# A change to a kernel

A Trainium2 kernel in Tile. Each change is traced through the code before it is run; then its result is given, and at the end why.

## The inputs

The reference program's inputs, by name, type and shape:

~~~text
L0_attn_u: float32 [4, 1024, 128]
L0_attn_A_log: float32 [128, 16]
L0_attn_W_x: float32 [96, 128]
L0_attn_W_dt: float32 [128, 64]
L0_attn_b_dt: float32 [128]
L0_attn_D_param: float32 [128]
L0_ffn_w_router: float32 [8, 128]
L0_ffn_w_up: float32 [8, 512, 128]
L0_ffn_b_up: float32 [8, 512]
L0_ffn_w_down: float32 [8, 128, 512]
L0_ffn_b_down: float32 [8, 128]
L1_attn_w_lin: float32 [496, 128]
L1_ffn_Wqkv: float32 [6, 128, 3072]
L1_ffn_q_scale: float32 [6, 64]
L1_ffn_k_scale: float32 [6, 64]
L1_ffn_Wo: float32 [6, 1024, 128]
L1_ffn_ln_g: float32 [6, 128]
L1_ffn_ln_b: float32 [6, 128]
L1_ffn_W1: float32 [6, 128, 682]
L1_ffn_b1: float32 [6, 682]
L1_ffn_W2: float32 [6, 341, 128]
L1_ffn_b2: float32 [6, 128]
~~~

## The kernel

This version passes the check below. Parts that the changes do not touch are left out, as marked.

~~~python
from contextlib import ExitStack
import numpy as np
import concourse.bass as bass
import concourse.tile as tile
from concourse import mybir
# ... lines 6 to 11 stand in the diff
PSUM = bass.MemoryType.PSUM
P = 128
NB, SEQ, D = 4, 1024, 128
NT = NB * SEQ
NTILE = NT // P
TPB = SEQ // P
BLK = 512
NBLK = NT // BLK
STATE, RANK = 16, 64
NEXP, UP = 8, 512
NUC = UP // P
# ... lines 23 to 33 stand in the diff
    return bass.AP(base.tensor, base.offset, [list(base.ap[0]), [1, n_outer], [1, n_inner]])
@with_exitstack
def sandwich(ctx: ExitStack, tc: tile.TileContext, io: dict, out: bass.AP, stages=(1, 2, 3, 4)):
    nc = tc.nc
# ... lines 38 to 52 stand in the diff
        return ps1.tile([P, 512], F32, tag="ps1", name=name)
    def banks(name):
        return ps2.tile([P, 2, 512], F32, tag="ps2", name=name)
    def layernorm(dst, src, n):
        st = small.tile([P, n, 6], F32, tag="st", name="st")
        mv = small.tile([P, n, 2], F32, tag="mv", name="mv")
        rs = small.tile([P, n], F32, tag="rs", name="rs")
        for g in range(n):
# ... lines 61 to 67 stand in the diff
            )
    def transpose4(name, pieces):
        ps = bank(name)
        v = ps.rearrange("p (g f) -> p g f", g=4)
        for g, piece in enumerate(pieces):
            p, m = piece.shape
            nc.tensor.transpose(v[:m, g, :p], piece, ident[:p, :p])
        return v
    def outer_norm_T(pool, dst, name):
        for blk in range(NBLK):
            xn = pool.tile([P, 4, D], F32, tag="xn", name=f"{name}_xn")
            layernorm(xn, x[:, 4 * blk : 4 * blk + 4, :], 4)
            ps = transpose4(f"{name}_T", [xn[:, g, :] for g in range(4)])
            nc.scalar.copy(dst(blk), ps.rearrange("p g f -> p (g f)"))
    def add_normed(pool, blk, yT, name):
        ps = transpose4(f"{name}_b", [yT[:, g * P : (g + 1) * P] for g in range(4)])
        yn = pool.tile([P, 4, D], F32, tag="xn", name=f"{name}_yn")
        layernorm(yn, ps, 4)
        xs = x[:, 4 * blk : 4 * blk + 4, :]
        nc.gpsimd.tensor_tensor(out=xs, in0=xs, in1=yn, op=ALU.add)
    if 1 in stages:
        mamba(tc, io, banks, bank, outer_norm_T, add_normed)
    if 2 in stages:
# ... lines 91 to 100 stand in the diff
    with tc.tile_pool(name="m1", bufs=1) as one, tc.tile_pool(name="m2", bufs=2) as two, tc.tile_pool(
        name="m3", bufs=3
    ) as three:
        wx = one.tile([P, RANK + 2 * STATE], F32, name="wx")
        wdt = one.tile([RANK, D], F32, name="wdt")
        bdt = one.tile([P, 1], F32, name="bdt")
        dpar = one.tile([P, 1], F32, name="dpar")
        a_neg = one.tile([P, STATE], F32, name="a_neg")
        for t, k in ((wx, "W_xT"), (wdt, "W_dtT"), (bdt, "b_dt"), (dpar, "D_param"), (a_neg, "A_log")):
            dma(out=t, in_=io[k])
        nc.scalar.activation(a_neg, a_neg, AF.Exp)
        nc.vector.tensor_scalar(a_neg, a_neg, -1.0, None, ALU.mult)
        wrep = one.tile([P, 2 * STATE, P], F32, name="wrep")
        nc.vector.tensor_copy(wrep, wx[:, RANK:, None].to_broadcast([P, 2 * STATE, P]))
        uT = one.tile([P, NT], F32, name="uT")
        dt = one.tile([P, NT], F32, name="dt")
        ex = one.tile([P, NT], F32, name="ex")
        outer_norm_T(two, lambda blk: uT[:, blk * BLK : (blk + 1) * BLK], "m")
        for blk in range(NBLK):
            sl = slice(blk * BLK, (blk + 1) * BLK)
            pr = bank("pr")
            nc.tensor.matmul(pr[:RANK, :], wx[:, :RANK], uT[:, sl], start=True, stop=True)
            dtr = two.tile([RANK, BLK], F32, name="dtr")
            nc.scalar.copy(dtr, pr[:RANK, :])
            pz = bank("pz")
            nc.tensor.matmul(pz, wdt, dtr, start=True, stop=True)
            za = two.tile([P, BLK], F32, name="za")
            nc.scalar.activation(za, pz, AF.Abs, bias=bdt)
            nc.scalar.activation(ex[:, sl], za, AF.Exp, scale=-1.0)
            nc.vector.tensor_scalar(dt[:, sl], pz, bdt, 0.0, ALU.add, ALU.max)
        for b in range(NB):
            sl = slice(b * SEQ, (b + 1) * SEQ)
            w = two.tile([P, SEQ], F32, name="w")
            lw = two.tile([P, SEQ], F32, name="lw")
            nc.vector.tensor_scalar(w, ex[:, sl], 1.0, None, ALU.add)
            nc.scalar.activation(lw, w, AF.Ln)
            nc.vector.scalar_tensor_tensor(w, w, -1.0, ex[:, sl], ALU.add, ALU.subtract)
            nc.gpsimd.tensor_tensor(out=lw, in0=lw, in1=w, op=ALU.subtract)
            nc.gpsimd.tensor_tensor(out=dt[:, sl], in0=dt[:, sl], in1=lw, op=ALU.add)
        for b in range(NB):
            sl = slice(b * SEQ, (b + 1) * SEQ)
            dtu = two.tile([P, SEQ], F32, name="dtu")
            nc.gpsimd.tensor_tensor(out=dtu, in0=dt[:, sl], in1=uT[:, sl], op=ALU.mult)
            y = two.tile([P, SEQ], F32, name="y")
            def spread(n, name):
                ps = banks(name)
                for j in range(2):
                    nc.tensor.matmul(
                        ps[:, j, :],
                        wrep[:, n, :],
                        uT[:, b * SEQ + j * BLK : b * SEQ + (j + 1) * BLK],
# ... lines 152 to 154 left out
                return ps.rearrange("p j f -> p (j f)")
            for n in range(STATE):
                ab = three.tile([P, SEQ], F32, name="ab")
                nc.scalar.activation(ab, dt[:, sl], AF.Exp, scale=a_neg[:, n : n + 1])
                h = three.tile([P, SEQ], F32, name="h")
                db = three.tile([P, SEQ], F32, name="db")
                nc.vector.tensor_tensor(out=db, in0=spread(n, "bsel"), in1=dtu, op=ALU.mult)
                nc.vector.tensor_tensor_scan(h, ab, db, 0.0, ALU.mult, ALU.add)
                hc = y if n == 0 else db
                nc.vector.tensor_tensor(out=hc, in0=spread(STATE + n, "csel"), in1=h, op=ALU.mult)
                if n:
                    nc.gpsimd.tensor_tensor(out=y, in0=y, in1=hc, op=ALU.add)
            nc.vector.scalar_tensor_tensor(y, uT[:, sl], dpar, y, ALU.mult, ALU.add)
            for j in range(2):
                add_normed(two, 2 * b + j, y[:, j * BLK : (j + 1) * BLK], "m")
def moe(tc, io, banks, bank, outer_norm_T, add_normed, transpose4, ident):
    nc = tc.nc
    dma = nc.sync.dma_start
    with tc.tile_pool(name="e1", bufs=1) as one, tc.tile_pool(name="e2", bufs=2) as two, tc.tile_pool(
        name="e3", bufs=4
    ) as four:
        wr = one.tile([P, NEXP], F32, name="wr")
        bup = one.tile([P, NEXP, NUC], F32, name="bup")
        bdn = one.tile([NEXP, D], F32, name="bdn")
        wup = one.tile([P, NEXP, UP], F32, name="wup")
        wdn = one.tile([P, NEXP, NUC, D], F32, name="wdn")
        for t, k in ((wr, "w_rT"), (bup, "b_upT"), (bdn, "b_dn")):
            dma(out=t, in_=io[k])
        for e in range(NEXP):
            dma(out=wup[:, e, :], in_=io["w_upT"][:, e, :])
            dma(out=wdn[:, e, :, :], in_=io["w_dnT"][:, e, :, :])
        xT = one.tile([P, NT], F32, name="xT")
        outer_norm_T(two, lambda blk: xT[:, blk * BLK : (blk + 1) * BLK], "e")
        pl = bank("pl")[:, : NTILE * NEXP].rearrange("p (t e) -> p t e", e=NEXP)
        for t in range(NTILE):
            nc.tensor.matmul(pl[:, t, :], xT[:, t * P : (t + 1) * P], wr, start=True, stop=True)
        lg = one.tile([P, NTILE, NEXP], F32, name="lg")
        nc.vector.tensor_copy(lg, pl)
        rank = one.tile([P, NEXP], F32, name="rank")
        for e in range(NEXP):
            nc.gpsimd.memset(rank[:, e : e + 1], float(NEXP - e))
        full = [P, NTILE, NEXP]
        gates = one.tile(full, F32, name="gates")
        top = one.tile([P, 2, NTILE], F32, name="top")
        best = one.tile([P, NTILE], F32, name="best")
        hot = [one.tile(full, F32, name=f"hot{i}") for i in range(2)]
        for i in range(2):
            nc.vector.tensor_reduce(out=top[:, i, :], in_=lg, op=ALU.max, axis=AX.X)
            nc.vector.tensor_tensor(
                out=hot[i], in0=lg, in1=top[:, i, :, None].to_broadcast(full), op=ALU.is_equal
            )
            nc.vector.tensor_tensor(
                out=hot[i], in0=hot[i], in1=rank[:, None, :].to_broadcast(full), op=ALU.mult
# ... lines 208 to 221 left out
        nc.vector.tensor_tensor(out=ed, in0=top[:, 1, :], in1=top[:, 0, :], op=ALU.subtract)
        nc.scalar.activation(ed, ed, AF.Exp)
        nc.vector.tensor_scalar(best, ed, 1.0, None, ALU.add)
        nc.vector.reciprocal(wgt[:, 0, :], best)
        nc.vector.tensor_tensor(out=wgt[:, 1, :], in0=ed, in1=wgt[:, 0, :], op=ALU.mult)
        for i in range(2):
            nc.vector.tensor_tensor(
                out=hot[i], in0=hot[i], in1=wgt[:, i, :, None].to_broadcast(full), op=ALU.mult
            )
        nc.vector.tensor_tensor(out=gates, in0=hot[0], in1=hot[1], op=ALU.add)
        gT = one.tile([NEXP, NT], F32, name="gT")
        for q in range(NBLK):
            ps = transpose4("gTp", [gates[:, 4 * q + g, :] for g in range(4)])
            nc.scalar.copy(
                gT[:, q * BLK : (q + 1) * BLK], ps[:NEXP].rearrange("p g f -> p (g f)")
            )
        sel = one.tile([NEXP, NEXP, P], F32, name="sel")
        nc.vector.tensor_copy(sel, ident[:NEXP, :NEXP, None].to_broadcast([NEXP, NEXP, P]))
        for blk in range(NBLK):
            sl = slice(blk * BLK, (blk + 1) * BLK)
            py = banks("py")[:, 0, :]
            nc.tensor.matmul(py, bdn, gT[:, sl], start=True, stop=False)
            def down(e, uc, hg):
                last = e == NEXP - 1 and uc == NUC - 1
                nc.tensor.matmul(py, wdn[:, e, uc, :], hg, start=False, stop=last)
            waiting = []
            for e in range(NEXP):
                pg = bank("pg")
                nc.tensor.matmul(pg, sel[:, e, :], gT[:, sl], start=True, stop=True)
                gb = two.tile([P, BLK], F32, name="gb")
                nc.scalar.copy(gb, pg)
                for uc in range(NUC):
                    pu = bank("pu")
                    nc.tensor.matmul(
                        pu, wup[:, e, uc * P : (uc + 1) * P], xT[:, sl], start=True, stop=True
                    )
                    hg = four.tile([P, BLK], F32, name="hg")
                    nc.scalar.activation(hg, pu, AF.Gelu, bias=bup[:, e, uc : uc + 1])
                    nc.vector.tensor_tensor(out=hg, in0=hg, in1=gb, op=ALU.mult)
                    waiting.append((e, uc, hg))
                    if len(waiting) > 2:
                        down(*waiting.pop(0))
            for w in waiting:
                down(*w)
            yT = two.tile([P, BLK], F32, name="yT")
            nc.scalar.copy(yT, py)
            add_normed(two, blk, yT, "e")
def dynconv(tc, io, banks, bank, outer_norm_T, add_normed, ident):
    nc = tc.nc
    dma = nc.sync.dma_start
    with tc.tile_pool(name="c1", bufs=1) as one, tc.tile_pool(name="c2", bufs=2) as two:
        wl = one.tile([P, CH * CK], F32, name="wl")
        dma(out=wl, in_=io["w_linT"])
        row = PADL + SEQ
        xp = one.tile([P, NB, row], F32, name="xp")
        nc.gpsimd.memset(xp[:, :, :PADL], 0.0)
        outer_norm_T(
            two,
            lambda blk: xp[:, blk // 2, PADL + (blk % 2) * BLK : PADL + (blk % 2 + 1) * BLK],
            "c",
        )
        for blk in range(NBLK):
            b = blk // 2
            yT = two.tile([P, BLK], F32, name="yT")
            for g in range(4):
                t0 = (blk % 2) * BLK + g * P
                pw = bank("pw")
                nc.tensor.matmul(
                    pw[:, : CH * CK], xp[:, b, PADL + t0 : PADL + t0 + P], wl, start=True, stop=True
                )
                pv = pw[:, : CH * CK].rearrange("p (h k) -> p h k", k=CK)
                mx = two.tile([P, CH], F32, name="mx")
                nc.vector.tensor_reduce(out=mx, in_=pv, op=ALU.max, axis=AX.X)
                ew = two.tile([P, CH, CK], F32, name="ew")
                nc.vector.tensor_tensor(
                    out=ew, in0=pv, in1=mx[:, :, None].to_broadcast([P, CH, CK]), op=ALU.subtract
                )
                nc.scalar.activation(ew, ew, AF.Exp)
                sm = two.tile([P, CH], F32, name="sm")
                nc.vector.tensor_reduce(out=sm, in_=ew, op=ALU.add, axis=AX.X)
                nc.vector.reciprocal(sm, sm)
                nc.vector.tensor_tensor(
                    out=ew, in0=ew, in1=sm[:, :, None].to_broadcast([P, CH, CK]), op=ALU.mult
                )
                wr = two.tile([P, CK, CH, CR], F32, name="wr")
                for r in range(CR):
                    eng = nc.gpsimd if r % 4 == 0 else nc.scalar
                    copy = eng.tensor_copy if r % 4 == 0 else eng.copy
                    copy(wr[:, :, :, r], ew.rearrange("p h k -> p k h"))
                pr = two.tile([P, CK, P], F32, name="pr")
                for k0 in range(0, CK, 8):
                    n = min(8, CK - k0)
                    pb = banks("pb").rearrange("p j (k f) -> p (j k) f", f=P)
                    for k in range(n):
                        nc.tensor.transpose(
                            pb[:, k, :], wr[:, k0 + k].rearrange("p h r -> p (h r)"), ident
                        )
                    nc.vector.tensor_tensor(
                        out=pr[:, k0 : k0 + n, :],
                        in0=pb[:, :n, :],
                        in1=window(xp[:, b, :], t0 + k0, n, P),
                        op=ALU.mult,
                    )
                nc.vector.tensor_reduce(
                    out=yT[:, g * P : (g + 1) * P],
                    in_=pr.rearrange("p k f -> p f k"),
                    op=ALU.add,
# ... lines 329 to 584 stand in the diff
    inv_freq = (f(1.0) / f(10000.0) ** (half / f(DH))).astype(f)
    t = np.arange(SEQ, dtype=f)
    fr = t[:, None] * inv_freq[None, :]
    base = (half + f(0.4 * DH)) / f(1.4 * DH)
    sc = base[None, :] ** ((t - f(SEQ // 2)) / f(WIN // 2))[:, None]
    cos, sin = np.cos(fr), np.sin(fr)
    rows = []
    for s in (f(8.0) * sc, f(1.0) / sc):
        rows.append(np.concatenate([cos * s, cos * s], -1))
        rows.append(np.concatenate([-sin * s, sin * s], -1))
# ... lines 595 to 605 stand in the diff
    swap = lambda a: np.concatenate([a[:, DH // 2 :], a[:, : DH // 2]], -1)
    return {
        "u": c(i["L0_attn_u"]),
        "A_log": c(i["L0_attn_A_log"]),
        "W_xT": c(i["L0_attn_W_x"].T),
        "W_dtT": c(i["L0_attn_W_dt"].T),
        "b_dt": c(i["L0_attn_b_dt"][:, None]),
        "D_param": c(i["L0_attn_D_param"][:, None]),
        "w_rT": c(i["L0_ffn_w_router"].T),
        "w_upT": c(i["L0_ffn_w_up"].transpose(2, 0, 1)),
        "b_upT": c(i["L0_ffn_b_up"].reshape(NEXP, NUC, P).transpose(2, 0, 1)),
# ... lines 617 to 623 stand in the diff
        "ln_bT": c(i["L1_ffn_ln_b"].T),
        "W1": c(i["L1_ffn_W1"]),
        "b1T": c(i["L1_ffn_b1"].T),
        "W2": c(i["L1_ffn_W2"]),
        "b2T": c(i["L1_ffn_b2"].T),
        "rot": rotary(),
        "mask": band(),
    }
def kernel(**inputs):
    import concourse.bacc as bacc
    from concourse.bass_utils import run_bass_kernel_spmd
    nc = bacc.Bacc("TRN2", target_bir_lowering=False, num_devices=1)
    given = layouts({k: np.asarray(v) for k, v in inputs.items()})
    arrays = {f"in_{k}": a for k, a in given.items()}
    io = {
        k: nc.dram_tensor(f"in_{k}", a.shape, mybir.dt.from_np(a.dtype), kind="ExternalInput").ap()
        for k, a in given.items()
    }
    out = nc.dram_tensor("out_0", (NB, SEQ, D), F32, kind="ExternalOutput").ap()
    with tile.TileContext(nc) as tc:
        sandwich(tc, io, out)
    r = run_bass_kernel_spmd(nc, [arrays], core_ids=[0])
    return r.results[0]["out_0"]
~~~

## The check

Each version is built for the chip and then run in the instruction-level simulator with its race detector on. The run must end, and the outputs must be finite and agree with the reference within bounds. A version can fail by a data race, a semaphore race, a deadlock, NaN or inf, wrong values, a read of memory that it has not written, or a refusal by the build. The simulator fills memory that was never written with NaN and refuses most reads of bytes that still belong to an earlier tile. Tile gives a tile its slot at its first write; tiles of one tag take their slots in the order in which the code first writes them, while other ready work may be reordered; a deadlock over slots is found when the kernel is built.

## Change 1, to the kernel above

~~~diff
--- before.py
+++ after.py
@@ -6,6 +6,7 @@
 from concourse.masks import make_identity
 from concourse._compat import with_exitstack
 F32 = mybir.dt.float32
+BF16 = mybir.dt.bfloat16
 AF = mybir.ActivationFunctionType
 ALU = mybir.AluOpType
 AX = mybir.AxisListType
@@ -23,11 +24,11 @@
 CH, CK, CR = 16, 31, 8
 PADL = CK - 1
 DEPTH, HEADS, DH, WIN = 6, 16, 64, 32
+PRE = 3 * WIN
 INNER = HEADS * DH
 DI = 341
-KC = 96
 EPS = 1e-5
-BIG = 3.0e38
+BIG = 1.0e30
 DI_CHUNKS = [(0, 128), (128, 128), (256, 85)]
 def window(ap, first, n_outer, n_inner):
     base = ap[:, first : first + 1]
@@ -38,15 +39,18 @@
     dma = nc.sync.dma_start
     const = ctx.enter_context(tc.tile_pool(name="const", bufs=1))
     small = ctx.enter_context(tc.tile_pool(name="small", bufs=4))
-    ps1 = ctx.enter_context(tc.tile_pool(name="ps1", bufs=4, space=PSUM))
-    ps2 = ctx.enter_context(tc.tile_pool(name="ps2", bufs=2, space=PSUM))
+    front = ctx.enter_context(ExitStack())
+    ps1 = front.enter_context(tc.tile_pool(name="ps1", bufs=4, space=PSUM))
+    ps2 = front.enter_context(tc.tile_pool(name="ps2", bufs=2, space=PSUM))
     ident = const.tile([P, P], F32, name="ident")
     make_identity(nc, ident)
-    mhalf = const.tile([P, HEADS], F32, name="mhalf")
+    mhalf = const.tile([P, 2, HEADS], F32, name="mhalf")
     nc.gpsimd.memset(mhalf, -0.5)
-    x = const.tile([P, NTILE, D], F32, name="x")
+    x = front.enter_context(tc.tile_pool(name="xp", bufs=1)).tile([P, NTILE, D], F32, name="x")
     xin = io["u"].rearrange("b (t p) d -> p (b t) d", p=P)
     xout = out.rearrange("b (t p) d -> p (b t) d", p=P)
+    dram = ctx.enter_context(tc.tile_pool(name="dram", bufs=1, space=bass.MemoryType.DRAM))
+    kept = [dram.tile([P, 4, D], F32, name=f"kept{blk}") for blk in range(NBLK)]
     for b in range(NB):
         dma(out=x[:, b * TPB : (b + 1) * TPB, :], in_=xin[:, b * TPB : (b + 1) * TPB, :])
     def bank(name):
@@ -61,7 +65,7 @@
             nc.vector.bn_stats(out=st[:, g, :], in_=src[:, g, :])
             nc.vector.bn_aggr(out=mv[:, g, :], in_=st[:, g, :])
         nc.vector.tensor_scalar(rs, mv[:, :, 1], EPS, None, ALU.add)
-        nc.gpsimd.tensor_tensor(out=rs, in0=rs, in1=mhalf[:, :n], op=ALU.pow)
+        nc.gpsimd.tensor_tensor(out=rs, in0=rs, in1=mhalf[:, 0, :n], op=ALU.pow)
         for g in range(n):
             nc.vector.tensor_scalar(
                 dst[:, g, :], src[:, g, :], mv[:, g, 0:1], rs[:, g : g + 1], ALU.subtract, ALU.mult
@@ -91,10 +95,10 @@
         moe(tc, io, banks, bank, outer_norm_T, add_normed, transpose4, ident)
     if 3 in stages:
         dynconv(tc, io, banks, bank, outer_norm_T, add_normed, ident)
-    if 4 in stages:
-        transformer(tc, io, banks, bank, outer_norm_T, add_normed, transpose4, layernorm, small, mhalf)
-    for b in range(NB):
-        dma(out=xout[:, b * TPB : (b + 1) * TPB, :], in_=x[:, b * TPB : (b + 1) * TPB, :])
+    for blk in range(NBLK):
+        dma(out=kept[blk], in_=x[:, 4 * blk : 4 * blk + 4, :])
+    front.close()
+    transformer(tc, io, small, ident, mhalf, kept, xout, layernorm)
 def mamba(tc, io, banks, bank, outer_norm_T, add_normed):
     nc = tc.nc
     dma = nc.sync.dma_start
@@ -329,256 +333,336 @@
                     axis=AX.X,
                 )
             add_normed(two, blk, yT, "c")
-def transformer(tc, io, banks, bank, outer_norm_T, add_normed, transpose4, layernorm, small, mhalf):
+def transformer(tc, io, small, ident, mhalf, kept, xout, layernorm):
     nc = tc.nc
     dma = nc.sync.dma_start
-    with tc.tile_pool(name="t1", bufs=1) as one, tc.tile_pool(name="t2", bufs=2) as two:
-        hT = one.tile([P, NB, SEQ], F32, name="hT")
-        outer_norm_T(two, lambda blk: hT[:, blk // 2, (blk % 2) * BLK : (blk % 2 + 1) * BLK], "t")
-        tab = one.tile([P, 4, TPB, DH], F32, name="tab")
-        scl = one.tile([P, DEPTH, 4, DH], F32, name="scl")
-        mask = one.tile([P, 2, KC], F32, name="mask")
+    HALF = P // 2
+    with tc.tile_pool(name="t1", bufs=1) as one, tc.tile_pool(name="t2", bufs=2) as two, tc.tile_pool(
+        name="t3", bufs=3
+    ) as three, tc.tile_pool(name="q1", bufs=2, space=PSUM) as q1, tc.tile_pool(
+        name="q2", bufs=3, space=PSUM
+    ) as q2:
+        def bank(name):
+            return q1.tile([P, 512], F32, tag="q1", name=name)
+        def banks(name):
+            return q2.tile([P, 2, 512], F32, tag="q2", name=name)
+        COLS = PRE + SEQ + 2 * WIN + 2
+        hs = [one.tile([P, NB, COLS], F32, name=f"hs{k}") for k in range(2)]
+        for k in range(2):
+            nc.gpsimd.memset(hs[k][:, :, : PRE + 1], 0.0)
+            nc.gpsimd.memset(hs[k][:, :, PRE + SEQ :], 0.0)
+        def halves(k, b, c0, n):
+            return [
+                (slice(0, HALF), hs[k][:HALF, b, PRE + c0 : PRE + c0 + n]),
+                (slice(HALF, P), hs[k][HALF:, b, PRE + c0 + 1 : PRE + c0 + 1 + n]),
+            ]
+        mask = one.tile([P, 2, 64], BF16, name="mask")
+        identb = one.tile([P, P], BF16, name="identb")
+        nc.vector.tensor_copy(identb, ident)
         lng = one.tile([P, DEPTH], F32, name="lng")
         lnb = one.tile([P, DEPTH], F32, name="lnb")
         b1 = one.tile([P, 2, 3, DEPTH], F32, name="b1")
         b2 = one.tile([P, DEPTH], F32, name="b2")
-        for t, k in ((tab, "rot"), (mask, "mask"), (lng, "ln_gT"), (lnb, "ln_bT"), (b2, "b2T")):
+        maskf = one.tile([P, 2, 64], F32, name="maskf")
+        for t, k in ((maskf, "mask"), (lng, "ln_gT"), (lnb, "ln_bT"), (b2, "b2T")):
             dma(out=t, in_=io[k])
-        dma(
-            out=scl.rearrange("p l s d -> p (l s d)"),
-            in_=io["qk_scale"].rearrange("l s d -> (l s d)").partition_broadcast(P),
-        )
+        nc.vector.tensor_copy(mask, maskf)
         for g in range(2):
             for k, (c0, m) in enumerate(DI_CHUNKS):
                 dma(out=b1[:m, g, k, :], in_=io["b1T"][g * DI + c0 : g * DI + c0 + m, :])
+        def transpose4(name, pieces):
+            ps = bank(name)
+            v = ps.rearrange("p (g f) -> p g f", g=4)
+            for g, piece in enumerate(pieces):
+                nc.tensor.transpose(v[:, g, :], piece, ident)
+            return v
+        for blk in range(NBLK):
+            xn = two.tile([P, 4, D], F32, tag="xn", name="t_xn")
+            xs = two.tile([P, 4, D], F32, tag="ge", name="t_x")
+            dma(out=xs, in_=kept[blk])
+            layernorm(xn, xs, 4)
+            ps = transpose4("t_T", [xn[:, g, :] for g in range(4)])
+            flat = ps.rearrange("p g f -> p (g f)")
+            for rows, dst in halves(0, blk // 2, (blk % 2) * BLK, BLK):
+                nc.scalar.copy(dst, flat[rows])
         def weights(l):
-            wqkv = two.tile([P, 3 * INNER], F32, tag="wqkv", name=f"wqkv{l}")
-            wo = two.tile([P, INNER // P, D], F32, tag="wo", name=f"wo{l}")
+            wqk = two.tile([P, 2 * INNER], F32, tag="wqk", name=f"wqk{l}")
+            wvwo = two.tile([P, 2, INNER // P, D], F32, tag="zT", name=f"wvwo{l}")
+            wv, wo = wvwo[:, 0], wvwo[:, 1]
+            wvo = two.tile([P, 2, INNER // P, D], F32, tag="wvo", name=f"wvo{l}")
             w1 = two.tile([P, 2 * DI], F32, tag="w1", name=f"w1_{l}")
             w2 = two.tile([P, 3, D], F32, tag="w2", name=f"w2_{l}")
-            for s in range(3):
+            for s in range(2):
                 dma(
-                    out=wqkv[:, s * INNER : (s + 1) * INNER],
+                    out=wqk[:, s * INNER : (s + 1) * INNER],
                     in_=io["Wqkv"][l, :, s * INNER : (s + 1) * INNER],
                 )
+            dma(out=wv, in_=io["WvT"][l])
             dma(out=wo, in_=io["Wo"][l].rearrange("(k p) d -> p k d", p=P))
             dma(out=w1, in_=io["W1"][l])
             dma(out=w2[:, :2, :], in_=io["W2"][l, : 2 * P].rearrange("(k p) d -> p k d", p=P))
             dma(out=w2[: DI - 2 * P, 2, :], in_=io["W2"][l, 2 * P :])
+            for j in range(2):
+                ps = banks("vo")
+                for a in range(4):
+                    for e in range(2):
+                        rows = slice(e * 64, (e + 1) * 64)
+                        nc.tensor.matmul(
+                            ps[:, e, a * P : (a + 1) * P],
+                            wv[rows, 4 * j + a, :],
+                            wo[rows, 4 * j + a, :],
+                            start=True,
+                            stop=True,
+                        )
+                nc.scalar.copy(
+                    wvo[:, :, 4 * j : 4 * j + 4, :].rearrange("p e a d -> p e (a d)"), ps
+                )
             rot = two.tile([P, 4, TPB, DH], F32, tag="rot", name=f"rot{l}")
+            scl = two.tile([P, 4, DH], F32, tag="scl", name=f"scl{l}")
+            dma(out=rot, in_=io["rot"])
+            dma(
+                out=scl.rearrange("p s d -> p (s d)"),
+                in_=io["qk_scale"][l].rearrange("s d -> (s d)").partition_broadcast(P),
+            )
             for s in range(4):
                 nc.gpsimd.tensor_tensor(
                     out=rot[:, s],
-                    in0=tab[:, s],
-                    in1=scl[:, l, s, None, :].to_broadcast([P, TPB, DH]),
+                    in0=rot[:, s],
+                    in1=scl[:, s, None, :].to_broadcast([P, TPB, DH]),
                     op=ALU.mult,
                 )
-            return wqkv, wo, w1, w2, rot
-        def shifted(b):
-            xs = two.tile([P, WIN + SEQ], F32, tag="xs", name="xs")
-            half = P // 2
-            nc.gpsimd.memset(xs[:, : WIN + 1], 0.0)
-            nc.scalar.copy(xs[:half, WIN:], hT[:half, b, :])
-            nc.gpsimd.tensor_copy(xs[half:, WIN + 1 :], hT[half:, b, : SEQ - 1])
-            return xs
-        def project(xs, t, w):
-            wqkv, rot = w[0], w[4]
-            lhs = xs[:, WIN + t * P : WIN + (t + 1) * P]
+            return wqk, wvo, w1, w2, rot
+        full = [P, HEADS, DH]
+        half = [P, HEADS, DH // 2]
+        def project(b, t, w):
+            wqk, rot = w[0], w[4]
+            lhs = hs[0][:, b, PRE + t * P : PRE + (t + 1) * P]
             rs = []
+            ss = small.tile([P, 2, HEADS], F32, tag="ss", name="ss")
             for s in range(2):
                 ps = banks("qk")
                 for j in range(2):
                     nc.tensor.matmul(
                         ps[:, j, :],
                         lhs,
-                        wqkv[:, s * INNER + j * 512 : s * INNER + (j + 1) * 512],
+                        wqk[:, s * INNER + j * 512 : s * INNER + (j + 1) * 512],
                         start=True,
                         stop=True,
                     )
                 pv = ps.rearrange("p j (h d) -> p (j h) d", d=DH)
-                sq = two.tile([P, HEADS, DH], F32, tag="sq", name="sq")
+                sq = two.tile(full, F32, tag="sq", name="sq")
                 nc.scalar.activation(sq, pv, AF.Square)
-                ss = small.tile([P, HEADS], F32, tag="ss", name="ss")
-                nc.vector.tensor_reduce(out=ss, in_=sq, op=ALU.add, axis=AX.X)
-                nc.vector.tensor_scalar(ss, ss, 1e-24, None, ALU.max)
-                nc.gpsimd.tensor_tensor(out=ss, in0=ss, in1=mhalf, op=ALU.pow)
-                r = two.tile([P, HEADS, DH], F32, tag="r", name="r")
-                full = [P, HEADS, DH]
-                half = [P, HEADS, DH // 2]
+                nc.vector.tensor_reduce(out=ss[:, s, :], in_=sq, op=ALU.add, axis=AX.X)
+                r = two.tile(full, F32, tag=f"r{s}", name="r")
+                rb = two.tile(full, F32, tag="rb", name="rb")
                 cos, sin = rot[:, 2 * s, t, None, :], rot[:, 2 * s + 1, t, None, :]
                 nc.vector.tensor_tensor(out=r, in0=pv, in1=cos.to_broadcast(full), op=ALU.mult)
                 for lo, hi in ((0, DH // 2), (DH // 2, 0)):
                     nc.vector.tensor_tensor(
-                        out=sq[:, :, lo : lo + DH // 2],
+                        out=rb[:, :, lo : lo + DH // 2],
                         in0=pv[:, :, hi : hi + DH // 2],
                         in1=sin[:, :, lo : lo + DH // 2].to_broadcast(half),
                         op=ALU.mult,
                     )
-                nc.vector.tensor_tensor(out=r, in0=r, in1=sq, op=ALU.add)
+                nc.gpsimd.tensor_tensor(out=r, in0=r, in1=rb, op=ALU.add)
+                rs.append(r)
+            nc.vector.tensor_scalar(ss, ss, 1e-24, None, ALU.max)
+            nc.gpsimd.tensor_tensor(out=ss, in0=ss, in1=mhalf, op=ALU.pow)
+            for s in range(2):
                 nc.gpsimd.tensor_tensor(
-                    out=r, in0=r, in1=ss[:, :, None].to_broadcast(full), op=ALU.mult
-                )
-                rs.append(r)
-            v = two.tile([KC, 2, INNER], F32, tag="v", name="v")
-            for c in range(2):
-                for j in range(2):
-                    pv = bank("pv")
-                    nc.tensor.matmul(
-                        pv[:KC, :],
-                        xs[:, t * P + c * 64 : t * P + c * 64 + KC],
-                        wqkv[:, 2 * INNER + j * 512 : 2 * INNER + (j + 1) * 512],
-                        start=True,
-                        stop=True,
-                    )
-                    nc.scalar.copy(v[:, c, j * 512 : (j + 1) * 512], pv[:KC, :])
-            return rs, v
+                    out=rs[s], in0=rs[s], in1=ss[:, s, :, None].to_broadcast(full), op=ALU.mult
+                )
+            return rs
         def turn(rs, prev_k):
             qT = two.tile([P, 8, P], F32, tag="qT", name="qT")
             kT = two.tile([P, 8, WIN + P], F32, tag="kT", name="kT")
             for r, dst in zip(rs, (qT, kT[:, :, WIN:])):
                 rp = r.rearrange("p (a e) d -> p a (e d)", e=2)
-                for j in range(2):
-                    pt = transpose4("qkT", [rp[:, 4 * j + g, :] for g in range(4)])
-                    nc.scalar.copy(dst[:, 4 * j : 4 * j + 4, :], pt)
+                pt = banks("qkT").rearrange("p j (a f) -> p (j a) f", f=P)
+                for a in range(8):
+                    nc.tensor.transpose(pt[:, a, :], rp[:, a, :], ident)
+                nc.scalar.copy(dst, pt)
             if prev_k is None:
                 nc.gpsimd.memset(kT[:, :, :WIN], 0.0)
             else:
                 nc.gpsimd.tensor_copy(kT[:, :, :WIN], prev_k[:, :, P:])
             return qT, kT
         def scores(t, qT, kT):
-            ats = []
-            for g in range(2):
-                ps = banks("sim")
-                sv = ps[:, :, : 4 * KC].rearrange("p e (a k) -> p e a k", k=KC)
-                for a in range(4):
+            ps = banks("sim")
+            sv = ps.rearrange("p e (a k) -> p e a k", k=2 * WIN)
+            m = mask[:, 0 if t == 0 else 1, None, :].to_broadcast([P, 8, 2 * WIN])
+            for e in range(2):
+                nc.tensor.matmul(sv[:, e], identb, m, start=True, stop=False, skip_group_check=True)
+            for a in range(8):
+                for c in range(4):
                     for e in range(2):
-                        for c in range(2):
-                            nc.tensor.matmul(
-                                sv[c * 64 : (c + 1) * 64, e, a, :],
-                                qT[e * 64 : (e + 1) * 64, 4 * g + a, c * 64 : (c + 1) * 64],
-                                kT[e * 64 : (e + 1) * 64, 4 * g + a, c * 64 : c * 64 + KC],
-                                start=True,
-                                stop=True,
-                            )
-                full = [P, 8, KC]
-                at = two.tile(full, F32, tag="at", name="at", bufs=3)
-                m = mask[:, 0 if t == 0 else 1, None, :]
-                for e in range(2):
-                    nc.vector.tensor_tensor(
-                        out=at[:, 4 * e : 4 * e + 4, :],
-                        in0=sv[:, e],
-                        in1=m.to_broadcast([P, 4, KC]),
-                        op=ALU.min,
-                    )
-                mx = small.tile([P, 8], F32, tag="mx", name="mx")
-                nc.vector.tensor_reduce(out=mx, in_=at, op=ALU.max, axis=AX.X)
-                nc.vector.tensor_tensor(
-                    out=at, in0=at, in1=mx[:, :, None].to_broadcast(full), op=ALU.subtract
-                )
-                nc.scalar.activation(at, at, AF.Exp)
-                sm = small.tile([P, 8], F32, tag="sm", name="sm")
-                nc.vector.tensor_reduce(out=sm, in_=at, op=ALU.add, axis=AX.X)
-                nc.vector.reciprocal(sm, sm)
-                nc.gpsimd.tensor_tensor(
-                    out=at, in0=at, in1=sm[:, :, None].to_broadcast(full), op=ALU.mult
-                )
-                ats.append(at)
-            return ats
-        def mix(b, t, w, ats, v):
-            wo = w[1]
-            oT = two.tile([P, 8, P], F32, tag="oT", name="oT")
-            for g in range(2):
-                aT = two.tile([KC, 8, P], F32, tag="aT", name="aT")
-                for e in range(2):
-                    pt = transpose4("aTp", [ats[g][:, 4 * e + a, :] for a in range(4)])
-                    nc.scalar.copy(aT[:, 4 * e : 4 * e + 4, :], pt[:KC])
-                po = bank("po").rearrange("p (a i) -> p a i", i=P)
-                for a in range(4):
+                        rows = slice(e * 64, (e + 1) * 64)
+                        cols = slice(c * WIN, (c + 1) * WIN)
+                        nc.tensor.matmul(
+                            sv[cols, e, a, :],
+                            qT[rows, a, cols],
+                            kT[rows, a, c * WIN : (c + 2) * WIN],
+                            start=False,
+                            stop=True,
+                            skip_group_check=True,
+                        )
+            mx = small.tile([P, 2, 8], F32, tag="mx", name="mx")
+            nc.vector.tensor_reduce(
+                out=mx.rearrange("p e a -> p (e a)"),
+                in_=ps.rearrange("p e (a k) -> p (e a) k", k=2 * WIN),
+                op=ALU.max,
+                axis=AX.X,
+            )
+            at = three.tile([P, 8, 2, 2 * WIN], F32, tag="at", name="at")
+            nc.vector.tensor_tensor(
+                out=at.rearrange("p a e k -> p e a k"),
+                in0=sv,
+                in1=mx[:, :, :, None].to_broadcast([P, 2, 8, 2 * WIN]),
+                op=ALU.subtract,
+            )
+            av = at.rearrange("p a e k -> p (a e) k")
+            nc.scalar.activation(av, av, AF.Exp)
+            sm = small.tile([P, HEADS], F32, tag="sm", name="sm")
+            nc.vector.tensor_reduce(out=sm, in_=av, op=ALU.add, axis=AX.X)
+            nc.vector.reciprocal(sm, sm)
+            nc.gpsimd.tensor_tensor(
+                out=av, in0=av, in1=sm[:, :, None].to_broadcast([P, HEADS, 2 * WIN]), op=ALU.mult
+            )
+            return at
+        def windows(b, t, chunks):
+            px = bank("px").rearrange("p (c f) -> p c f", f=P)
+            for i, c in enumerate(chunks):
+                c0 = PRE + t * P + (c - 1) * WIN
+                nc.tensor.transpose(px[:, i, :], hs[0][:, b, c0 : c0 + P], ident)
+            xw = three.tile([P, 4, P], F32, tag="xw", name="xw")
+            n = len(chunks)
+            nc.scalar.copy(xw[:, 4 - n :, :], px[:, :n, :])
+            return xw
+        def mix(b, t, w, at, before):
+            wvo = w[1]
+            xw = windows(b, t, range(4))
+            if before is None:
+                before = windows(b, t, (-2, -1))
+            pt = banks("aTp").rearrange("p j (a f) -> p (j a) f", f=P)
+            for a in range(8):
+                nc.tensor.transpose(pt[:, a, :], at[:, a].rearrange("p e k -> p (e k)"), ident)
+            aT = two.tile([P, 8, P], F32, tag="aT", name="aT")
+            nc.scalar.copy(aT, pt)
+            zT = two.tile([P, 2, 4, 8, WIN], F32, tag="zT", name="zT")
+            for j in range(2):
+                pz = banks("z").rearrange("p e (c a q) -> p e c a q", c=2, a=8)
+                for i in range(2):
+                    c = 2 * j + i
                     for e in range(2):
-                        head = 8 * g + 2 * a + e
-                        for c in range(2):
-                            nc.tensor.matmul(
-                                po[e * 64 : (e + 1) * 64, a, c * 64 : (c + 1) * 64],
-                                v[:, c, head * DH : (head + 1) * DH],
-                                aT[:, 4 * e + a, c * 64 : (c + 1) * 64],
-                                start=True,
-                                stop=True,
-                            )
-                nc.scalar.copy(oT[:, 4 * g : 4 * g + 4, :], po)
+                        rows = slice(e * 64, (e + 1) * 64)
+                        nc.tensor.matmul(
+                            pz[:, e, i],
+                            (xw if e == 0 else xw if c > 1 else before)[rows, (c + 2 * e) % 4, :],
+                            aT[rows, :, c * WIN : (c + 1) * WIN],
+                            start=True,
+                            stop=True,
+                        )
+                nc.scalar.copy(
+                    zT[:, :, 2 * j : 2 * j + 2].rearrange("p e c a q -> p e (c a q)"),
+                    pz.rearrange("p e c a q -> p e (c a q)"),
+                )
             py = bank("py")
             for a in range(8):
-                nc.tensor.matmul(py[:, :P], wo[:, a, :], oT[:, a, :], start=a == 0, stop=a == 7)
-            dst = hT[:, b, t * P : (t + 1) * P]
-            nc.vector.tensor_tensor(out=dst, in0=py[:, :P], in1=dst, op=ALU.add)
-        def attention(b, w, between):
-            xs = shifted(b)
-            rs, v = project(xs, 0, w)
-            qT, kT = turn(rs, None)
-            for t in range(TPB):
-                ats = scores(t, qT, kT)
-                this_v = v
-                if t + 1 < TPB:
-                    rs, v = project(xs, t + 1, w)
-                mix(b, t, w, ats, this_v)
-                next(between, None)
-                if t + 1 < TPB:
-                    qT, kT = turn(rs, kT)
-        def feedforward(b, l, w):
+                for e in range(2):
+                    nc.tensor.matmul(
+                        py[:, :P],
+                        wvo[:, e, a, :],
+                        zT[:, e, :, a, :],
+                        start=a + e == 0,
+                        stop=a + e == 8,
+                    )
+            for (rows, src), (_, dst) in zip(halves(0, b, t * P, P), halves(1, b, t * P, P)):
+                nc.vector.tensor_tensor(out=dst, in0=py[rows, :P], in1=src, op=ALU.add)
+            return xw
+        def feedforward(b, j, l, w):
             w1, w2 = w[2], w[3]
-            xs = shifted(b)
-            xns = []
-            for j in range(2):
-                c0 = WIN + j * BLK
-                ps = transpose4("fT", [xs[:, c0 + g * P : c0 + (g + 1) * P] for g in range(4)])
-                xn = two.tile([P, 4, D], F32, tag="xn", name="fxn")
-                layernorm(xn, ps, 4)
-                xns.append(xn)
-                yield
-            for j in range(2):
-                pt = transpose4("fB", [xns[j][:, g, :] for g in range(4)])
-                xT = two.tile([P, BLK], F32, tag="xT", name="fxT")
-                nc.scalar.activation(
-                    xT,
-                    pt.rearrange("p g f -> p (g f)"),
-                    AF.Identity,
-                    bias=lnb[:, l : l + 1],
-                    scale=lng[:, l : l + 1],
-                )
-                prods = []
-                for k, (u0, m) in enumerate(DI_CHUNKS):
-                    pg = bank("pg")
-                    nc.tensor.matmul(pg[:m], w1[:, DI + u0 : DI + u0 + m], xT, start=True, stop=True)
-                    ge = two.tile([P, BLK], F32, tag="ge", name="ge")
-                    nc.scalar.activation(ge[:m], pg[:m], AF.Gelu, bias=b1[:m, 1, k, l : l + 1])
-                    pa = bank("pa")
-                    nc.tensor.matmul(pa[:m], w1[:, u0 : u0 + m], xT, start=True, stop=True)
-                    pd = two.tile([P, BLK], F32, tag="pd", name="pd", bufs=3)
-                    nc.vector.scalar_tensor_tensor(
-                        pd[:m], pa[:m], b1[:m, 0, k, l : l + 1], ge[:m], ALU.add, ALU.mult
-                    )
-                    prods.append(pd)
-                yield
-                py = bank("fy")
-                for k, (u0, m) in enumerate(DI_CHUNKS):
-                    nc.tensor.matmul(py, w2[:m, k, :], prods[k][:m], start=k == 0, stop=k == 2)
-                dst = hT[:, b, j * BLK : (j + 1) * BLK]
-                nc.vector.scalar_tensor_tensor(dst, py, b2[:, l : l + 1], dst, ALU.add, ALU.add)
-        w = weights(0)
-        between = iter(())
-        for l in range(DEPTH):
-            ahead = None
-            for b in range(NB):
-                attention(b, w, between)
-                for _ in between:
-                    pass
-                if b == 0 and l + 1 < DEPTH:
-                    ahead = weights(l + 1)
-                between = feedforward(b, l, w)
-            w = ahead
-        for _ in between:
-            pass
+            c0 = PRE + j * BLK
+            ps = transpose4("fT", [hs[1][:, b, c0 + g * P : c0 + (g + 1) * P] for g in range(4)])
+            xn = two.tile([P, 4, D], F32, tag="xn", name="fxn")
+            layernorm(xn, ps, 4)
+            yield
+            pt = transpose4("fB", [xn[:, g, :] for g in range(4)])
+            xT = two.tile([P, BLK], F32, tag="xT", name="fxT")
+            nc.scalar.activation(
+                xT,
+                pt.rearrange("p g f -> p (g f)"),
+                AF.Identity,
+                bias=lnb[:, l : l + 1],
+                scale=lng[:, l : l + 1],
+            )
+            prods = []
+            for k, (u0, m) in enumerate(DI_CHUNKS):
+                pg = bank("pg")
+                nc.tensor.matmul(pg[:m], w1[:, DI + u0 : DI + u0 + m], xT, start=True, stop=True)
+                ge = two.tile([P, BLK], F32, tag="ge", name="ge")
+                nc.scalar.activation(ge[:m], pg[:m], AF.Gelu, bias=b1[:m, 1, k, l : l + 1])
+                pa = bank("pa")
+                nc.tensor.matmul(pa[:m], w1[:, u0 : u0 + m], xT, start=True, stop=True)
+                pd = two.tile([P, BLK], F32, tag="pd", name="pd", bufs=3)
+                nc.vector.scalar_tensor_tensor(
+                    pd[:m], pa[:m], b1[:m, 0, k, l : l + 1], ge[:m], ALU.add, ALU.mult
+                )
+                prods.append(pd)
+            yield
+            py = bank("fy")
+            for k, (u0, m) in enumerate(DI_CHUNKS):
+                nc.tensor.matmul(py, w2[:m, k, :], prods[k][:m], start=k == 0, stop=k == 2)
+            for (rows, src), (_, dst) in zip(halves(1, b, j * BLK, BLK), halves(0, b, j * BLK, BLK)):
+                nc.vector.scalar_tensor_tensor(
+                    dst, py[rows], b2[rows, l : l + 1], src, ALU.add, ALU.add
+                )
+        tiles = [(l, b, t) for l in range(DEPTH) for b in range(NB) for t in range(TPB)]
+        ws = {0: weights(0)}
+        pending = []
+        projected, attended = {}, {}
+        prev_k = None
+        seen = [None]
+        def ahead(i):
+            if i < len(tiles):
+                l, b, t = tiles[i]
+                projected[i] = project(b, t, ws[l])
+        def finish(i):
+            l, b, t = tiles[i]
+            seen[0] = mix(b, t, ws[l], attended.pop(i), seen[0] if t else None)
+            if t % 4 == 3:
+                pending.append(feedforward(b, t // 4, l, ws[l]))
+        ahead(0)
+        ahead(1)
+        for i, (l, b, t) in enumerate(tiles):
+            if (b, t) == (1, 0) and l + 1 < DEPTH:
+                ws[l + 1] = weights(l + 1)
+            qT, kT = turn(projected.pop(i), prev_k if t else None)
+            prev_k = kT
+            attended[i] = scores(t, qT, kT)
+            if i:
+                finish(i - 1)
+            ahead(i + 2)
+            if pending:
+                try:
+                    next(pending[0])
+                except StopIteration:
+                    pending.pop(0)
+        finish(len(tiles) - 1)
+        for f in pending:
+            for _ in f:
+                pass
         for blk in range(NBLK):
-            add_normed(two, blk, hT[:, blk // 2, (blk % 2) * BLK : (blk % 2 + 1) * BLK], "t")
+            ps = bank("t_b")
+            v = ps.rearrange("p (g f) -> p g f", g=4)
+            for g in range(4):
+                for rows, src in halves(0, blk // 2, (blk % 2) * BLK + g * P, P):
+                    nc.tensor.transpose(v[:, g, rows], src, ident[rows, rows])
+            yn = two.tile([P, 4, D], F32, tag="xn", name="t_yn")
+            layernorm(yn, v, 4)
+            xs = two.tile([P, 4, D], F32, tag="ge", name="t_x")
+            dma(out=xs, in_=kept[blk])
+            nc.gpsimd.tensor_tensor(out=yn, in0=yn, in1=xs, op=ALU.add)
+            dma(out=xout[:, 4 * blk : 4 * blk + 4, :], in_=yn)
 def rotary():
     f = np.float32
     half = np.arange(0, DH, 2, dtype=f)
@@ -595,11 +679,11 @@
     t4 = np.stack(rows).astype(f)
     return np.ascontiguousarray(t4.reshape(4, TPB, P, DH).transpose(2, 0, 1, 3))
 def band():
-    i = (np.arange(P) % 64)[:, None]
-    j = np.arange(KC)[None, :]
+    i = (np.arange(P) % WIN)[:, None]
+    j = np.arange(2 * WIN)[None, :]
     ok = (j >= i) & (j <= i + WIN)
-    first = ok & ((np.arange(P)[:, None] >= 64) | (j >= WIN))
-    return np.where(np.stack([first, ok], 1), np.float32(BIG), np.float32(-BIG)).astype(np.float32)
+    first = ok & ((np.arange(P)[:, None] >= WIN) | (j >= WIN))
+    return np.where(np.stack([first, ok], 1), np.float32(0.0), np.float32(-BIG)).astype(np.float32)
 def layouts(i):
     c = np.ascontiguousarray
     qs, ks = i["L1_ffn_q_scale"], i["L1_ffn_k_scale"]
@@ -617,7 +701,10 @@
         "w_dnT": c(i["L0_ffn_w_down"].reshape(NEXP, D, NUC, P).transpose(3, 0, 2, 1)),
         "b_dn": c(i["L0_ffn_b_down"]),
         "w_linT": c(i["L1_attn_w_lin"].T),
-        "Wqkv": c(i["L1_ffn_Wqkv"]),
+        "Wqkv": c(i["L1_ffn_Wqkv"][:, :, : 2 * INNER]),
+        "WvT": c(
+            i["L1_ffn_Wqkv"][:, :, 2 * INNER :].reshape(DEPTH, D, INNER // P, P).transpose(0, 3, 2, 1)
+        ),
         "qk_scale": c(np.stack([qs, swap(qs), ks, swap(ks)], 1)),
         "Wo": c(i["L1_ffn_Wo"]),
         "ln_gT": c(i["L1_ffn_ln_g"].T),
~~~

### Trace

1. The hunks in order.
- `BF16` and `PRE = 96` are added, `KC` goes, and `BIG` becomes 1e30.
- `ps1`, `ps2` and `x` move into the `front` stack. `mhalf` becomes [P,2,16]. Eight DRAM tiles `kept` are added.
- `layernorm` reads `mhalf[:, 0, :n]`.
- `x` is stored to `kept`, `front.close()` runs, and `transformer` now writes `xout`.
- `transformer` is rewritten.
  - PSUM pools are `q1` (2×1 bank) and `q2` (3×2 banks).
  - State is `hs[0..1]`, [P,4,1186].
  - New tiles are a bf16 `mask` and `identb`, and `wvo` built on chip.
  - Scores are seeded by a mask matmul.
  - `windows` is added and `mix` uses row tiles, the loop is pipelined, and the final transposes are done in halves.
- `band` gives [P,2,64] of 0 or -BIG. `layouts` adds `WvT`.

2. PSUM space. q1 takes 2 banks and q2 takes 3×2 = 6, which is 8. `front.close()` releases `ps1` and `ps2` first, so the pools fit exactly.

3. SBUF space, bytes per partition.
- `hs`: COLS = 96+1024+64+2 = 1186, so 2×4×1186×4 = 37952. The rest of `one` is about 1.5 KiB.
- `two`, per slot: xn 2048, ge 2048, wqk 8192, zT 8192, wvo 8192, w1 2728, w2 1536, rot 8192, scl 1024, sq/r0/r1/rb 16384, qT 4096, kT 5120, aT 4096, xT 2048. That is 73896, and ×2 gives 147792. `pd` adds 6144.
- `three`: (4096+2048)×3 = 18432.
- `small`, four slots of st 96, mv 32, rs 16, ss 128, mx 64, sm 64: about 1.6 to 1.8 KiB. `const` takes 640.
- Sum: 37952 + 1512 + 147792 + 6144 + 18432 + 1600 + 640 = 214072.
- This is above 212992, the roughly 208 KiB that the Trainium skill ("SBUF — State Buffer") leaves once the descriptor scratch is reserved. It is below the 229376 active bytes.
- The exact limit of this build and the padding are not printed. A refusal for space is possible, and about 1 KiB decides it.

4. Are `hs` reads written first?
- Memsets cover columns 0..96 and 1120..1185.
- `halves` writes rows 0..63 at 96..1119 and rows 64..127 at 97..1120.
- `windows` reads from c0 = 96+(−2−1)·32 = 0 at t=0. At t=7, c=3 it reads 96+896+64 = 1056 up to 1183, below 1186.
- `hs[1]` is read in `feedforward` at 96..607 for j=0. The lower rows come from tiles 0..3. The upper rows come from column 96 (memset) and 97..608.
- With two chunks only `xw[:, 2:4]` is written. `before` is read only for e=1 with c=0,1, at index (c+2)%4 = 2 and 3, which are those chunks.

5. Does `before` hold the right keys? For e=1 the rows 64..127 of a chunk hold tokens starting at (c−1)·32+64.
- c=2 uses chunk 0: tokens 32..95, which equals keys (2−1)·32 to 95.
- c=0 uses previous chunk 2: −128+32+64 = −32, correct.
- `xw` has three slots, and at most the previous, the current and one extra tile are live.

6. Does the pipeline overwrite `hs[0]` too early?
- `feedforward(b,0)` is queued at `finish(3)` in trip 4. It advances in trips 4 and 5 and writes `hs[0]` tokens 0..511 at the end of trip 6. The upper rows reach column 96+512.
- `project` of tile 4 was issued in trip 2 and `mix` of tile 4 in trip 5, both before that write.
- `mix` of tile 5, in trip 6 before the write, starts at token 608.
- `feedforward(b,1)` writes in trip 10, after `finish(7)` in trip 8. The next layer reads batch b 24 trips later.

7. Weights.
- `ws[l+1]` is traced at (b,t) = (1,0), trip 32l+8. Its first use is `ahead` in trip 32l+30.
- The slots it reuses belong to layer l−1, whose last `feedforward` finishes in trip 32l+2.
- `wvwo` shares tag "zT" and is released after the `vo` matmuls, so the two slots rotate without a cycle.
- In `vo`, e=0 goes to bank 0 and e=1 to bank 1, so the row tiles are in different banks.

8. Score accumulation.
- The mask matmul with `start=True` covers 512 columns × 128 partitions of each bank, which sets all bits.
- The 32×64 score matmuls with `start=False` then add.
- Row tile e writes `sv[cols, e]`, bank e. `pz[:, e, i]` is likewise bank e.
- The additive −1e30 fits bf16, and key j = i+32 is always open, so each row sum is positive.

9. The `py` group in `mix`. It has `start=a + e == 0` and `stop=a + e == 8`.
- start is true only at (0,0).
- stop needs a=7, e=1, the last matmul; a=8 does not occur.
- The group is well formed.

10. The final loop, blk=0, g=0. The line is `nc.tensor.transpose(v[:, g, rows], src, ident[rows, rows])`, with `ps = bank("t_b")`, one bank.
- The first call has `src` and `ident[0:64,0:64]` on partitions 0..63, and output on 128 partitions × columns 0..63.
- The second call has both operands on partitions 64..127, and output on the same 128 partitions × columns 64..127 of the same bank.
- The Trainium skill ("TensorE: Matmul & The Clock Gate") takes the row tile from the operands' start partition, so these are row tiles 0 and 64, issued back to back, eight per block.
- The Trainium skill ("PSUM — Partial Sum Buffer") states that two TensorE writes from different row tiles of one tiling mode into one bank × quadrant collide, and that software has to separate them.
- Tile gives two TensorE instructions queue order only. No line here places a wait between them or splits them over two banks, unlike `vo`, `sim` and `z`.
- This is an unordered PSUM bank conflict at the first pair.

11. Remaining places.
- `kept` tiles are pool tiles, so Tile orders the store before both loads.
- VectorE two-input operations in `halves` slice `py[rows]` and `src` at the same start partition.
- GpSimd operands (`r`, `rb`, `ss`, `yn`, `xs` among them) are all in SBUF.
- The moving operand with a step-0 broadcast and the four-dimensional views in `scores` have three free dimensions.

12. Ranking. The SBUF total of step 3 sits about 1 KiB over the approximate usable size and would be met first at build, but the exact limit is not printed, so it is only possible. The row-tile pair of step 10 is present on every schedule and follows from printed lines. The forecast is a PSUM bank conflict at the final transposes into `t_b`, with a space refusal as second.

Verdict before the run: it fails with a data race (chance of passing: 22 in 100).

### Result

The version was refused by the build.

~~~text
ValueError: Not enough space for pool "t3" with 18 kb per partition, max_allocated=0 in MemoryType.SB. There was 16.90625 kb per partition left
  Pool allocated at kernel.py:340
  line 731, in kernel: sandwich(tc, io, out)
~~~

## Trying a fix

Step 3 found this. The message's 18 kb is `t3`: three slots of `at` and `xw`, 18432 bytes. With 16.90625 kb left, 1120 bytes are missing. A repair must free them; the short-lived `scl` holds 2048 and can share tag `xT`, which keeps every pipeline depth.

~~~diff
--- before.py
+++ after.py
@@ -419,5 +419,5 @@
                 )
             rot = two.tile([P, 4, TPB, DH], F32, tag="rot", name=f"rot{l}")
-            scl = two.tile([P, 4, DH], F32, tag="scl", name=f"scl{l}")
+            scl = two.tile([P, 4, DH], F32, tag="xT", name=f"scl{l}")
             dma(out=rot, in_=io["rot"])
             dma(
~~~

Dropping tag `scl` frees 2048 bytes, leaving 18.90625 kb for 18 kb. `scl` fits an `xT` slot, and both kinds of tile are read out before the trace leaves `weights` or the `yield` step, so the rotation has no cycle. The remaining risk is a fault that the refusal hid, above all step 10: row tiles 0 and 64 write one `t_b` bank with only queue order, a hazard on the chip that the detector may report. Chance of passing: 70 in 100.

The patched version failed with a data race.

~~~text
PsumBankConflict: PSUM bank conflict (core 0): PE WRITE(t_b_43928) and the earlier PE WRITE(t_b_43928) both use PSUM bank 0, partitions 0-31, and nothing orders them: the earlier instruction is PE instruction #26937 and engine PE is only synchronized with PE instructions through #26933. PSUM collision: two Tensor Engine matmuls from different row tiles (stationary operands at SBUF partitions 0 and 64, tiling mode 64x128) write the same PSUM bank quadrant (partitions 0-127 and 0-127) without ordering. The PE array runs different row tiles of one tiling mode concurrently; on trn2 this is NRT error 1004 (PSUM_COLLISION) at 4 or more fp32 columns per matmul and silently wrong sums at 1-2 columns. Order the two with a semaphore wait, or put them on different banks. (neuron-cc's scheduler fences such pairs, in a pass concourse does not run; Tile serializes the accesses to each PSUM bank.)
[cut]
~~~

### A second try, on top of the first

The space fault is gone: the build passed and the run reached the final loop. The refusal had hidden step 10's fault, which now shows; the message is cut after it. PE instruction #26937 and the earlier write both go to `t_b_43928`, bank 0, from stationary partitions 0 and 64. For each g, `halves` yields rows 0 to 63 and then 64 to 127, and both `nc.tensor.transpose(v[:, g, rows], src, ident[rows, rows])` calls write all 128 partitions of the one bank. PE is synchronized only through #26933. A repair must give the bank one row tile. Using two banks would split each token's 128 features, which `layernorm` reads as one row. Gathering both halves into an `xT` tile first allows full transposes. The printed `vo`, `sim` and `z` matmuls already put row tile e in bank e.

~~~diff
--- before.py
+++ after.py
@@ -653,9 +653,8 @@
                 pass
         for blk in range(NBLK):
-            ps = bank("t_b")
-            v = ps.rearrange("p (g f) -> p g f", g=4)
-            for g in range(4):
-                for rows, src in halves(0, blk // 2, (blk % 2) * BLK + g * P, P):
-                    nc.tensor.transpose(v[:, g, rows], src, ident[rows, rows])
+            yT = two.tile([P, BLK], F32, tag="xT", name="t_yT")
+            for rows, src in halves(0, blk // 2, (blk % 2) * BLK, BLK):
+                nc.scalar.copy(yT[rows], src)
+            v = transpose4("t_b", [yT[:, g * P : (g + 1) * P] for g in range(4)])
             yn = two.tile([P, 4, D], F32, tag="xn", name="t_yn")
             layernorm(yn, v, 4)
~~~

Every transpose into `t_b` now has its operands on 128 partitions starting at 0, so no pair of row tiles meets in its bank. The two copies fill all of `yT`, 512 columns and 128 partitions, from written `hs[0]` columns. `xT` slots already hold 2048 bytes, so the space total stays, and each tile is read out within its trip. What remains is a wrong value or an ordering fault behind the cut message; the copies mirror those at the start of `transformer`. Chance of passing: 86 in 100.

The patched version passed the check.

The patch cures both faults in the check: the space total fits, and the final transposes use one row tile. The `t_b` conflict was seen only once space was freed; the passing run tested both hunks together, not on a chip. It gives up the separate `scl` slots, so loading scales can wait for `feedforward`'s readers of `xT`, and adds two copies per block before the transposes. "`vo`, `sim` and `z` matmuls already put row tile e in bank e" omits the `sim` mask matmuls, which use all 128 rows. The second try also misreads the message: #26937 is itself the earlier write, and the later one has no number there. "A repair must give the bank one row tile" is too strict: the message also allows a semaphore wait between the two writes.

## Why change 1 failed

By the message, a pool must fit in the bytes left per partition. Before the change, `project` reused `sq` as rotary scratch and had one tag `"r"`; `rb` and `r{s}` add 16384 bytes to `t2`.

As step 10 states, writes from different row tiles of one tiling mode into one bank and quadrant need separation. The old loop called `add_normed`, whose `transpose4` took unshifted 128-partition pieces of `hT`, so one row tile served the bank.

On a chip. The build refuses this version, so no program exists and nothing reaches a chip.

The trace in hindsight. Step 3 reached the cause: its total lay above 212992. Step 12 then ranked it second: "the exact limit is not printed, so it is only possible". It allowed for a limit above the usable size, although the skill page cited takes the 16 KiB scratch from the 224 KiB, and padding can only raise the sum. A space refusal comes at build, so it precedes the `t_b` pair of step 10. That pair was a real second fault, as the first try's run showed, so step 10 holds but does not decide this result.

Step 3 also miscounted: the rest of `one` is 256+256+24+24+144+24+512 = 1240 bytes, not 1512. The unpadded total is therefore 213800, not 214072, and still over by 808. The printed sizes do not account for the other 312 bytes of the shortfall.

In step 6, the distance to the next layer's read is wrong: its `project` of batch b's first tile is issued by `ahead` in trip 30 for b=0, which is 20 trips after the write in trip 10, not 24. The order still holds.

In step 11, the broadcast operand `m` is [P, 8, 64], which has two free dimensions, not three.

To carry over. When a change adds SBUF tags or pools, sum slots × bytes over all pools open together and compare with about 212992 bytes per partition. An unpadded total already above that ranks as a build refusal, ahead of any fault that needs the program to run. Such a fault is only hidden by the refusal and still has to be mended.
